# A change to a kernel

A Trainium2 kernel in raw Bass. Each change is traced through the code before it is run; then its result is given, and at the end why.

## The inputs

From the reference program:

~~~python
kernel_name = 'mk_adaln_attn_ffn_d1_seqx_r4_ac83b5'
~~~

The reference program's inputs, by name, type and shape:

~~~text
x: float32 [2, 1024, 256]
cond_8: float32 [2, 8]
L0_cond_W_base: float32 [256, 256]
L0_cond_b_base: float32 [256]
L0_cond_As: float32 [8, 16, 256]
L0_cond_Bs: float32 [8, 256, 16]
L0_attn_in_proj_w: float32 [1024, 256]
L0_attn_out_proj_w: float32 [256, 512]
L0_attn_conv_w_f: float32 [512, 4]
L0_attn_conv_b_f: float32 [512]
L0_attn_x_proj_w_f: float32 [48, 512]
L0_attn_dt_proj_w_f: float32 [512, 16]
L0_attn_dt_proj_b_f: float32 [512]
L0_attn_A_log_f: float32 [512, 16]
L0_attn_D_f: float32 [512]
L0_attn_conv_w_r: float32 [512, 4]
L0_attn_conv_b_r: float32 [512]
L0_attn_x_proj_w_r: float32 [48, 512]
L0_attn_dt_proj_w_r: float32 [512, 16]
L0_attn_dt_proj_b_r: float32 [512]
L0_attn_A_log_r: float32 [512, 16]
L0_attn_D_r: float32 [512]
L0_cond2_weight: float32 [8, 256, 256]
L0_cond2_mask: float32 [256, 256]
L0_cond2_bias: float32 [256]
L0_ffn_Wg: float32 [256, 8]
L0_ffn_bg: float32 [8]
L0_ffn_W1: float32 [8, 256, 1024]
L0_ffn_W2: float32 [8, 1024, 256]
L0_ffn_W3: float32 [8, 256, 1024]
~~~

## The kernel

This version passes the check below. Parts that the changes do not touch are left out, as marked.

~~~python
from contextlib import ExitStack
import numpy as np
import concourse.bass as bass
from concourse import mybir
F = mybir.dt.float32
I32 = mybir.dt.int32
U32 = mybir.dt.uint32
ALU = mybir.AluOpType
ACT = mybir.ActivationFunctionType
AX = mybir.AxisListType
NB, T, C = 2, 1024, 256
DI, NS, RK, KC = 512, 16, 16, 4
XD = RK + 2 * NS
E, H = 8, 1024
NTT = NB * T // 128
NT = (2 * NB * T + E * 127) // 128
PAD = KC - 1
NQ, NA = 2 * NB, 2 * NTT
# ... lines 19 to 60 stand in the diff
RT = {name: k + 1 for k, name in enumerate(ROUTE)}
def build(nc, d, out):
    ctx = ExitStack()
    with ctx:
        def sb(name, shape, dt=F):
            return ctx.enter_context(nc.sbuf_tensor(name, shape, dt))
        def sem(name):
            return ctx.enter_context(nc.semaphore("s_" + name))
        class Arena:
            def __init__(self, tensor):
                self.tensor, self.at = tensor, 0
            def view(self, *shape):
                n = int(np.prod(shape))
                v = self.tensor[:, self.at:self.at + n]
                self.at += n
                if len(shape) == 1:
                    return v
                names = [f"d{i}" for i in range(len(shape))]
                return v.rearrange(f"p ({' '.join(names)}) -> p {' '.join(names)}", **dict(zip(names[1:], shape[1:])))
        Y = [ctx.enter_context(nc.psum_tensor(f"ps_y{j}", [128, TH], F)) for j in range(2)]
        DU = ctx.enter_context(nc.psum_tensor("ps_du", [128, TH], F))
        U = ctx.enter_context(nc.psum_tensor("ps_u", [128, TH], F))
# ... lines 83 to 106 stand in the diff
        wmT = sb("wmT", [128, NB, 2, C])
        bb = sb("bb", [128, 2])
        ipT = sb("ipT", [128, 2, 2 * DI])
        opT = sb("opT", [128, 4, C])
        cw = sb("cw", [128, 2, 4, KC])
        cb = sb("cb", [128, 2, 4])
# ... lines 113 to 125 stand in the diff
        mi = sb("mi", [128, NTT, E], U32)
        warmed = sb("warmed", [128, 1])
# ... lines 128 to 131 left out
        HB = [slice(0, 512), slice(512, 1024)]
        QUARTERS = [slice(k * 128, k * 128 + 128) for k in range(4)]
# ... lines 134 to 155 left out
        l_w0, l_x0, l_ip, l_w, l_w2c, l_x, l_rc = (sem("l_" + n) for n in ("w0", "x0", "ip", "w", "w2c", "x", "rc"))
        l_late = sem("l_late")
# ... lines 158 to 164 stand in the diff
        l_w2 = [sem(f"l_w2_{k}") for k in range(NW)]
        l_xi = [sem(f"l_xi{k}") for k in range(3)]
        l_add = sem("l_add")
        W0, W1, WX, WL = 4 * 16, 8 * 16, 2 * 16, 4 * 16
        full = [sem(f"full{p}") for p in range(8)]
        freed = [sem(f"freed{p}") for p in range(8)]
        dv_bss, pe_wm, dv_wm, dv_An, ac_A, gp_dz, gp_pad, gp_dw = (
            sem(n) for n in ("bss", "pwm", "wm", "An", "A", "dz", "pad", "gdw"))
        ac_cv0, dv_cv, ac_xc, ac_sp, ac_se, ac_ln, gp_dt = (
            sem(n) for n in ("cv0", "cv", "xc", "sp", "se", "ln", "dt"))
# ... lines 175 to 186 stand in the diff
        dv_xw, pe_tx, ac_xT, pe_gu, ac_sg, dv_hm, pe_yy, ac_yo = (
            sem(n) for n in ("xw", "tx", "xT", "gu", "sg", "hm", "yy", "yo"))
        def whole(t):
            return t[tuple(slice(None) for _ in t.shape)]
        def unit(i):
            q, s = divmod(i, SL)
            return q, s // 32, s // 16 % 2, s % 16
        def width_at(q, th, m):
            return (8 * q + 4 * th + m) % KD
        def width_is_whole(e, k):
            if k < 2:
                e.wait_ge(gp_dt if k else dv_dt, 1)
# ... lines 199 to 207 stand in the diff
            return 8 * q + 4 * th + m + 1
        def has_x(e, q, m, h):
            if q == 0 and h == 0:
                e.wait_ge(ac_xc, m + 1)
# ... lines 212 to 218 stand in the diff
            e.wait_ge(full[p], k)
            return p
        def is_read(e, name):
            p, k = place[name]
            e.wait_ge(freed[p], k)
        blk = ctx.enter_context(nc.Block())
        @blk.tensor
        def _(e):
            def take(name, banks):
                p = min(banks, key=lambda c: taken[c])
                taken[p] = len(place) + 1
                if turns[p]:
                    e.wait_ge(freed[p], turns[p])
                turns[p] += 1
                place[name] = (p, turns[p])
                return p
            def is_free(name):
                p, k = place[name]
                e.wait_ge(freed[p], k)
# ... lines 238 to 254 left out
            def x_rows(q, h, banks, ks=(0, 1, 2, 3)):
                if ks[0] == 0:
                    take(("xd", q, h), banks)
                p = place["xd", q, h][0]
                for k in ks:
                    has_x(e, q, k, h)
                    t = e.matmul(PS[p][0:XD, :], xpT[:, q % 2, k, :], xc[q % 2][:, k, HB[h]], start=(k == 0),
                                 stop=(k == 3))
                if ks[-1] == 3:
                    t.then_inc(full[p], 1)
            def conv(q, m, h, ks, banks):
# ... lines 266 to 277 stand in the diff
            def step_width(q, th, m, banks):
                is_free(("xd", q, th))
# ... lines 280 to 339 left out
            def tile_lg(b, i):
                sT, p = tile_buffers(b, i)[3], place["XT", b, i][0]
                e.wait_ge(ac_XT, TILE_NO[b, i] + 1)
# ... lines 343 to 391 stand in the diff
                    e.wait_ge(dv_hc, owned(i))
                    e.matmul(Y[0][:, :], ident[:, :], hc[:, i % NP, 0, :], start=False, stop=True).then_inc(pe_y, 1)
                    return
# ... lines 395 to 401 stand in the diff
                e.matmul(PS[7][:, 0:C], xp[:, 0, PAD:PAD + 128], xp[:, 0, PAD:PAD + C], start=True, stop=True)
# ... lines 403 to 430 left out
            for p in range(2):
# ... lines 432 to 449 stand in the diff
                    in_proj(*IN_AT[i], side)
                if i in GATE_AT:
# ... lines 452 to 466 left out
            def last_x2(i):
# ... lines 468 to 471 left out
                e.matmul(PS[p][:, 0:C], ones_r, bias2, start=False, stop=True)
# ... lines 473 to 479 stand in the diff
                    out_block(1, 0, 1, both_side, (0, 1))
                if i >= LAG:
# ... lines 482 to 574 left out
        def _(e):
# ... lines 576 to 592 left out
            def first_conv(m):
                is_read(e, ("in", 0, m, 0))
                e.activation(xc[0][:, m, HB[0]], xp[:, m, 0:TH], ACT.Identity, bias=cb[:, 0, m:m + 1],
                             scale=cw[:, 0, m, 0:1]).then_inc(ac_cv0, 1)
            def first_silu(m):
                e.wait_ge(dv_cv, 3 * (m + 1))
                e.activation(xc[0][:, m, HB[0]], xc[0][:, m, HB[0]], ACT.Silu).then_inc(ac_xc, 1)
            def silu(q, m, h):
# ... lines 601 to 607 stand in the diff
                e.activation(xc[q % 2][:, m, HB[1 - h if q % 2 else h]], x, ACT.Silu,
                             bias=cb[:, q % 2, m:m + 1]).then_inc(freed[p], 1)
            def x_rows(q, h):
                p = is_full(e, ("xd", q, h))
                if q:
# ... lines 613 to 624 stand in the diff
                if k >= 2:
                    width_is_whole(e, k - 2)
                e.activation(sc1[:, m % 2, :], PS[p][:, :], ACT.Abs, bias=bias).then_inc(freed[p], 1)
# ... lines 628 to 642 left out
            def gate(b, h, m):
                p = is_full(e, ("z", b, h, m))
                loaded[0] = "silu"
                if (b, h) == (1, 0):
# ... lines 647 to 694 stand in the diff
                st, sX, sB, sT = tile_buffers(b, i)
                p = is_full(e, ("XT", b, i))
# ... lines 697 to 710 left out
                first_conv(m)
# ... lines 712 to 718 stand in the diff
            first_ln()
# ... lines 720 to 734 stand in the diff
                        step_width(q, th, 2 * pr + w)
                if i - 4 in STEP_AT:
# ... lines 737 to 801 left out
        def _(e):
            def first_conv(m, k):
# ... lines 804 to 808 left out
                e.scalar_tensor_tensor(acc, xp[:, m, k:k + TH], cw[:, 0, m, k:k + 1], acc, ALU.mult,
                                       ALU.add).then_inc(dv_cv, 1)
            def second_weights(b):
# ... lines 812 to 863 stand in the diff
                e.wait_ge(ac_ev, nth_sum(2 * b + 1, 1 - h, m))
                e.tensor_tensor(ya[:, m, HB[h]], ya[:, m, HB[h]], PS[p][:, :], ALU.mult).then_inc(freed[p], 1)
# ... lines 866 to 876 left out
            def tile(b, i):
                st, sX, sB, sT = tile_buffers(b, i)
# ... lines 879 to 921 left out
            e.tensor_tensor(dt[:, 0, :], dt[:, 0, :], sc1[:, 0, :], ALU.add).then_inc(dv_dt, 1)
            for p in range(2, 4):
# ... lines 924 to 935 stand in the diff
            for m in (3, 2):
# ... lines 937 to 951 left out
            def column(v, n):
                return v.rearrange("p (a o) -> p a o", o=1).to_broadcast([128, NA, n])
            for i in range(4, TPB):
# ... lines 955 to 960 stand in the diff
            e.wait_ge(l_rc, 16)
            e.tensor_tensor(oh, iot.rearrange("p (o a) e -> p o a e", o=1).to_broadcast([128, 2, NTT, E]),
# ... lines 963 to 1029 left out
            def scale(i):
# ... lines 1031 to 1042 left out
            for i in range(NT):
                if i + 1 < NT:
                    scale(i + 1)
                hidden(i, 0)
# ... lines 1047 to 1088 stand in the diff
            e.tensor_tensor(dgw, ident[:, :].rearrange("p (o f) -> p o f", o=1).to_broadcast([128, NB * E, 128]),
                            condb[:, :, :].rearrange("p b (g o) -> p (b g) o", o=1).to_broadcast([128, NB * E, 128]),
                            ALU.mult).then_inc(gp_dw, 1)
            def step_widths(q, th, pr):
                k = 8 * q + 4 * th + 2 * pr
                e.wait_ge(ac_sp, k + 2)
                e.wait_ge(ac_ln, k + 2)
                e.dma_start(dt[:, k % KD:k % KD + 2, :], sc1[:, :, :], accum_op=ALU.add).then_inc(l_dt, 16)
# ... lines 1097 to 1105 stand in the diff
                product(i)
            e.wait_ge(dv_rt, RT["cmp"])
# ... lines 1108 to 1145 left out
        def _(e):
            for dst, k in ((wrep, "wrep"), (bst, "BsT"), (asm, "As2"), (wbT, "WbT")):
                e.dma_start(whole(dst), d[k]).then_inc(l_w0, 16)
# ... lines 1149 to 1155 stand in the diff
            e.dma_start(out[NB * T:, :], xp[:, 0, PAD:PAD + C]).then_inc(l_dump, 16)
            e.dma_start(ya.rearrange("p a (g f) -> p (a g) f", g=2), d["w2c"]).then_inc(l_w2c, 16)
# ... lines 1158 to 1160 left out
            def keep_rows(q, h):
                if q == 0:
                    is_read(e, ("xd", 0, h))
                    e.dma_start(bc_dram[0][:, HB[h]], xd[RK:XD, HB[h]]).then_inc(l_bc, 16)
                    return
# ... lines 1166 to 1184 stand in the diff
                e.wait_ge(ac_X, TILE_NO[b, i] + 1)
                e.dma_start(X_dram[tt * 128:tt * 128 + 128, :], sX).then_inc(l_st[st], 16)
# ... lines 1187 to 1215 stand in the diff
                    for b in range(NB):
# ... lines 1217 to 1229 left out
                    e.dma_start(rv.tensor[:, 0:rv.at], d["rc"]).then_inc(l_rc, 16)
# ... lines 1231 to 1258 left out
            for i in range(NW, NT):
                to = expert(i)
# ... lines 1261 to 1322 left out
~~~

## The check

Each version is built for the chip and then run in the instruction-level simulator with its race detector on. The run must end, and the outputs must be finite and agree with the reference within bounds. A version can fail by a data race, a semaphore race, a deadlock, NaN or inf, wrong values, a read of memory that it has not written, or a refusal by the build. The simulator fills memory that was never written with NaN and refuses most reads of bytes that still belong to an earlier tile.

## Change 1, to the kernel above

~~~diff
--- before.py
+++ after.py
@@ -19,42 +19,47 @@
 TPB = T // 128
 SL, TH = 64, T // 2
 NU = NQ * SL
-OWN = (3, 7, 11, 15, 19, 23, 27, 31)
-NR, ND, NH, NP, KD, LAG, EV, NW = 3, 3, 3, 4, 6, 2, 4, 3
+FIRST = 16
+OWN_FIRST, OWN = (3, 7, 11, 15), ()
+NRB, NRC, NH, NP, KD, LAG, EV, NW = 6, 6, 5, 4, 6, 2, 4, 3
 def at(q, s):
     return q * SL + s
-STEP_AT = {3: (0, 0, 1), 22: (0, 1, 0), 36: (0, 1, 1), 54: (1, 0, 0), at(1, 3): (1, 0, 1),
-           at(1, 22): (1, 1, 0), at(1, 36): (1, 1, 1), at(1, 42): (2, 0, 0), at(2, 1): (2, 0, 1),
-           at(2, 18): (2, 1, 0), at(2, 33): (2, 1, 1), at(2, 46): (3, 0, 0), at(2, 59): (3, 0, 1),
-           at(3, 8): (3, 1, 0), at(3, 27): (3, 1, 1)}
-CONV_SLOTS = {1: (24, 26, 30, 32, 38, 40, 44, 46),
-              2: (at(1, 10), at(1, 12), at(1, 16), at(1, 18), at(1, 24), at(1, 26), at(1, 30), at(1, 32)),
-              3: (at(1, 59), at(1, 61), at(2, 21), at(2, 23), at(2, 27), at(2, 29), at(2, 36), at(2, 38))}
-CONV_AT = {9 + 2 * m_: (0, m_, 1) for m_ in range(4)}
+STEP_AT = {3: (0, 0, 1), 19: (0, 1, 0), 25: (0, 1, 1), 46: (1, 0, 0), 51: (1, 0, 1),
+           at(1, 14): (1, 1, 0), at(1, 25): (1, 1, 1), at(1, 42): (2, 0, 0), at(1, 62): (2, 0, 1),
+           at(2, 14): (2, 1, 0), at(2, 25): (2, 1, 1), at(2, 38): (3, 0, 0), at(2, 51): (3, 0, 1),
+           at(3, 7): (3, 1, 0), at(3, 24): (3, 1, 1)}
+CONV_SLOTS = {1: (21, 22, 30, 31, 34, 35, 38, 39),
+              2: (at(1, 17), at(1, 18), at(1, 21), at(1, 22), at(1, 30), at(1, 31), at(1, 34), at(1, 35)),
+              3: (at(2, 1), at(2, 2), at(2, 5), at(2, 6), at(2, 17), at(2, 18), at(2, 21), at(2, 22))}
+CONV_AT = {i: (0, m_, 1) for m_, i in enumerate((9, 10, 12, 13))}
 CONV_AT |= {i: (q_, g // 2, g % 2) for q_, slots in CONV_SLOTS.items() for g, i in enumerate(slots)}
-XD_AT = {19: (0, 1), 50: (1, 0), 52: (1, 1), at(1, 38): (2, 0), at(1, 40): (2, 1), at(2, 42): (3, 0), at(2, 44): (3, 1)}
+XD_AT = {16: (0, 1), 41: (1, 0), 48: (1, 1), at(1, 38): (2, 0), at(1, 39): (2, 1), at(2, 30): (3, 0), at(2, 31): (3, 1)}
 AHEAD = 8
 KEEP_AT = {i + AHEAD + 1: q_ for i, (q_, h_) in XD_AT.items() if h_}
-X1_AT = {0: (0, 1, 0), 1: (0, 1, 1), 56: (1, 0, 0), 57: (1, 0, 1), 59: (1, 1, 0), 60: (1, 1, 1)}
+X1_AT = {0: (0, 1, 0), 1: (0, 1, 1), 54: (1, 0, 0), 55: (1, 0, 1), 61: (1, 1, 0), 62: (1, 1, 1)}
 IN_AT = {5 + m_: (0, m_, 1) for m_ in range(4)}
-IN_AT |= {i: (1, k // 2, k % 2) for k, i in enumerate((62, 63, at(1, 1), at(1, 2), at(1, 5), at(1, 6), at(1, 8), at(1, 9)))}
-GATE_AT = {at(1, 44): (0, 1, 0), at(1, 45): (0, 1, 1), at(1, 49): (0, 1, 2), at(1, 50): (0, 1, 3),
-           at(2, 3): (0, 0, 0), at(2, 4): (0, 0, 1), at(2, 8): (0, 0, 2), at(2, 9): (0, 0, 3),
+IN_AT |= {at(1, i): (1, k // 2, k % 2) for k, i in enumerate((0, 1, 3, 4, 6, 7, 8, 9))}
+GATE_AT = {at(1, 46): (0, 1, 0), at(1, 47): (0, 1, 1), at(1, 50): (0, 1, 2), at(1, 51): (0, 1, 3),
+           at(2, 46): (0, 0, 0), at(2, 47): (0, 0, 1), at(2, 54): (0, 0, 2), at(2, 55): (0, 0, 3),
            at(3, 30): (1, 1, 0), at(3, 31): (1, 1, 1), at(3, 35): (1, 1, 2), at(3, 36): (1, 1, 3)}
 GATES = list(GATE_AT.values())
-LATE_AT = {at(2, 57): 0, at(2, 61): 1, at(3, 6): 2, at(3, 10): 3}
+LATE_AT = {at(3, 2): 0, at(3, 3): 1, at(3, 4): 2, at(3, 5): 3}
 YG_AT = {g + 3: x for g, x in GATE_AT.items() if g + 3 < NU}
-XT_AT = {at(1, 56): (0, 1), at(2, 15): (0, 0), at(3, 42): (1, 1), at(3, 55): (1, 0)}
+XT_AT = {at(1, 56): (0, 1), at(2, 61): (0, 0), at(3, 42): (1, 1), at(3, 55): (1, 0)}
 XT_NO = {(0, 1): 2, (0, 0): 3, (1, 1): 4, (1, 0): 5}
-OUT_AT = {at(1, 55): (0, 1, 0), at(1, 56): (0, 1, 1), at(2, 14): (0, 0, 0), at(2, 15): (0, 0, 1),
-          at(3, 41): (1, 1, 0), at(3, 42): (1, 1, 1)}
-TILE_AT = {at(2, 49): (0, 4), at(2, 53): (0, 5), at(2, 62): (0, 6), at(3, 2): (0, 7),
-           at(3, 11): (0, 0), at(3, 15): (0, 1), at(3, 19): (0, 2), at(3, 23): (0, 3),
-           at(3, 46): (1, 4), at(3, 50): (1, 5), at(3, 54): (1, 6), at(3, 58): (1, 7)}
+OUT_AT = {at(1, 55): (0, 1, 0), at(1, 56): (0, 1, 1), at(2, 62): (0, 0, 0), at(2, 63): (0, 0, 1),
+          at(3, 40): (1, 1, 0), at(3, 41): (1, 1, 1)}
+TILE_AT = {at(2, 33): (0, 4), at(2, 34): (0, 5), at(3, 14): (0, 6), at(3, 15): (0, 7),
+           at(3, 19): (0, 0), at(3, 20): (0, 1), at(3, 46): (0, 2), at(3, 47): (0, 3),
+           at(3, 51): (1, 4), at(3, 52): (1, 5), at(3, 56): (1, 6), at(3, 57): (1, 7)}
 TILES = list(TILE_AT.values()) + [(1, i) for i in range(4)]
 TILE_NO = {x: k for k, x in enumerate(TILES)}
-def turned(q, th):
-    return not (q == NQ - 1 and th)
+DU_AT = {16 * g - 5 + j + (3 if g == 1 else g == 7): (g, j) for g in range(1, 16) for j in range(2)}
+CD_AT = {(slots[2 * m] - 4 if m < 2 else slots[2 * m - 3] + 7): (q_, m) for q_, slots in CONV_SLOTS.items() for m in range(4)}
+SCATTER_AT = {i_: (0, 0, k) for k, i_ in enumerate((7, 8, 9, 10))}
+SCATTER_AT |= {22 + k: (0, 1, k) for k in range(4)}
+SCATTER_AT |= {32 * c_ - 12 + 2 * k: (c_ // 2, c_ % 2, k) for c_ in range(2, 2 * NQ) for k in range(4)}
+ZERO_AT = {i_: (c_, 2 * k) for c_ in range(2) for k, i_ in enumerate(range(12 * c_, 12 * c_ + 8))}
 ROUTE = ["ed", "idx", "oh", "mm", "dn", "rc", "wt", "cs", "cf", "pa0", "sh", "pa1", "tl", "tend", "tst", "cmp", "pa2",
          "pt", "posf", "posi", "hi", "lo", "hif", "lof", "hit", "rhs", "hot0", "hot1", "hot2", "hot3",
          "tok", "inv", "tokf", "des0", "des1", "des"]
@@ -83,24 +88,28 @@
         DE = [ctx.enter_context(nc.psum_tensor(f"ps_de{k}", [128, TH], F)) for k in range(2)]
         P2 = [ctx.enter_context(nc.psum_tensor(f"ps{i}", [128, 512], F)) for i in range(2)]
         PS = Y + [DU, U] + DE + P2
+        S = [[DU, DE[0]], [U, DE[1]]]
         X_dram = nc.dram_tensor("X_scratch", (NB * T, C), F, kind="Internal").ap()
         bc_dram = nc.dram_tensor("bc_scratch", (NB * 2, 2 * NS, T), F, kind="Internal").ap()
-        arena = sb("arena", [128, 43 * T + 8 * PAD])
+        dg_dram = nc.dram_tensor("dg_scratch", (2, NS, 128 * (TH + 1)), F, kind="Internal").ap()
+        arena = sb("arena", [128, 43 * T + 8 * PAD + T])
         am = Arena(arena)
         X = [am.view(2, T) for _ in range(NB)]
         xp = am.view(4, T + 2 * PAD)
         xc = [am.view(4, T) for _ in range(2)]
         dt, ya = am.view(KD, TH), am.view(4, T)
         sc1, cdiag = am.view(2, TH), am.view(2, 4, 128)
-        ring = am.view(NR, 2, 2, TH)
-        dA, hh, hc = am.view(ND, TH), am.view(NH, 2, TH), am.view(NP, 2, TH)
-        duA, uA = am.view(TH), am.view(2, 2, TH)
+        rb, rc = am.view(NRB, TH), am.view(NRC, TH)
+        hh, hc = am.view(NH, 2, TH), am.view(NP, 2, TH)
+        duA, duT = am.view(2, TH), am.view(2, 4, 256)
+        du1 = ya[:, 2, :].rearrange("p (j t) -> p j t", j=2)
         zl = [xp[:, m, 0:TH] for m in range(4)]
+        held = cdiag.rearrange("p a (b k) f -> p a b (k f)", b=2)
         sTt = [xc[0][:, c, 2 * C:4 * C] for c in range(2)]
         dgw = hc.rearrange("p a j t -> p (a j t)")[:, 0:NB * E * 128].rearrange("p (k f) -> p k f", f=128)
         xd = am.view(T)
         xd, rows = xd[0:XD, :], xd[64:65, 0:128 + C + E]
-        first = Arena(ring.rearrange("p a b n t -> p (a b n t)"))
+        first = Arena(rb.rearrange("p a t -> p (a t)"))
         asm, bst, bss, wbT = first.view(C), first.view(C), first.view(NB, C), first.view(2, C)
         ident = sb("ident", [128, 128])
         wrep = sb("wrep", [128, NB])
@@ -113,13 +122,12 @@
         xpT = sb("xpT", [128, 2, 4, XD])
         dtT = sb("dtT", [RK, 2, DI])
         dtb = sb("dtb", [128, 2, 4])
-        Al = sb("Al", [128, 2, 4, NS])
         An = sb("An", [128, 2, 4, NS])
         wg = sb("wg", [128, 2, E])
         b2c = sb("b2c", [128, 2])
         condb = sb("condb", [128, NB, E])
         wbot = sb("wbot", [128, NB, 2, C])
-        stg = sb("stg", [128, 2, 3, C])
+        stg = sb("stg", [128, 2, C])
         hlast = sb("hlast", [128, 4, NS])
         diag = sb("diag", [128, 2, 128])
         mx = sb("mx", [128, NTT, E])
@@ -158,7 +166,9 @@
         l_dump, l_bc = sem("l_dump"), sem("l_bc")
         l_dt = sem("l_dt")
         l_cd, l_D = [sem(f"l_cd{k}") for k in range(2)], sem("l_D")
-        l_ring = [sem(f"l_ring{k}") for k in range(NR)]
+        l_rb = [sem(f"l_rb{k}") for k in range(NRB)]
+        l_rcs = [sem(f"l_rcs{k}") for k in range(NRC)]
+        l_zero, l_dg, gp_zero = sem("l_zero"), sem("l_dg"), sem("zero")
         l_st = [sem(f"l_st{k}") for k in range(2 + 4)]
         l_lx = [sem(f"l_lx{k}") for k in range(4)]
         l_w13 = [sem(f"l_w13_{k}") for k in range(NW)]
@@ -175,12 +185,11 @@
         ac_dA, dv_du, gp_du, dv_u, gp_u, dv_sA, dv_sB, ac_hl, gp_hc, pe_y = (
             sem(n) for n in ("dA", "du", "gdu", "u", "gu_", "sA", "sB", "hl", "hc", "y"))
         dv_hc, dv_hl = sem("dhc"), sem("dhl")
-        ac_dc = sem("dc")
         dv_dt, gp_u0 = sem("ddt"), sem("gu0")
         gp_ei, ac_rw = sem("gei"), sem("arw")
         pe_last = sem("ylast")
         pe_D, ac_ev = (sem(n) for n in ("D", "ev"))
-        ac_yT, pe_back = sem("yT"), sem("back")
+        pe_u = sem("pu")
         ac_z = sem("z")
         ac_X, ac_XT, pe_lg, dv_mx, dv_lg, gp_sB = (sem(n) for n in ("X", "XT", "lg", "mx", "lgt", "gsB"))
         dv_rt, ac_ex, pe_rx, pe_inv = (sem(n) for n in ("rt", "ex", "rx", "inv"))
@@ -199,9 +208,19 @@
             else:
                 e.wait_ge(l_dt, 16 * (k // 2))
         def own(i):
-            return i % 32 in OWN
+            return i in OWN_FIRST if i < FIRST else i % 32 in OWN
         def owned(i):
-            return i // 32 * len(OWN) + sum(k <= i % 32 for k in OWN)
+            return sum(own(k) for k in range(i + 1))
+        def rb_has(e, i):
+            e.wait_ge(l_rb[i % NRB], 16 * (i // NRB + 1))
+        def rc_has(e, i):
+            e.wait_ge(l_rcs[i % NRC], 16 * (i // NRC + 1))
+        def made(i):
+            return i - FIRST + 1
+        def cd_of(q, m):
+            return duT[:, 1, :, :].rearrange("p k (a f) -> p k a f", a=2)[:, :, m % 2, :] if q == 0 and m >= 2 else cdiag[:, m % 2, :, :]
+        def du_of(g):
+            return du1 if g == 1 else duA
         def cols_of(q, th):
             return slice(th * TH, th * TH + TH) if q % 2 == 0 else slice(T - th * TH - TH, T - th * TH)
         def nth_sum(q, th, m):
@@ -212,7 +231,7 @@
             else:
                 is_read(e, ("cv", q, m, 1 - h if q % 2 else h))
         def tile_buffers(b, i):
-            return i % 2, stg[:, i % 2, 0, :], stg[:, i % 2, 1, :], stg[:, i % 2, 2, :]
+            return i % 2, held[:, i % 2, 0, :], held[:, i % 2, 1, :], stg[:, i % 2, :]
         place, turns, taken, early_turns = {}, [0] * 8, [0] * 8, []
         def is_full(e, name):
             p, k = place[name]
@@ -266,12 +285,12 @@
                 if ks[0] == 0:
                     for half in range(2):
                         is_free(("in", q // 2, m, half))
-                    e.wait_ge(l_cd[m % 2], 16 * (2 * q + m // 2 + 1))
+                    e.wait_ge(l_cd[m % 2], 16 * (2 * q + m // 2 + 1) if q else 32)
                     take(("cv", q, m, h), banks)
                 p = place["cv", q, m, h][0]
                 for k in ks:
                     f = (2 * PAD - k if q % 2 else k) + h * 512
-                    t = e.matmul(PS[p][:, :], cdiag[:, m % 2, k, :], xp[:, m, f:f + 512], start=(k == 0),
+                    t = e.matmul(PS[p][:, :], cd_of(q, m)[:, k, :], xp[:, m, f:f + 512], start=(k == 0),
                                  stop=(k == KC - 1))
                 if ks[-1] == KC - 1:
                     t.then_inc(full[p], 1)
@@ -343,49 +362,27 @@
                 for k in range(2):
                     e.matmul(PS[p][:, 0:E], sT[:, k * 128:k * 128 + 128], wg[:, k, :], start=(k == 0), stop=False)
                 e.matmul(PS[p][:, 0:E], ones_r, bgr, start=False, stop=True).then_inc(pe_lg, 1)
-            def turn_back(i):
-                qe, the, pre, _ = unit(i - 16)
-                for j in range(2):
-                    e.wait_ge(ac_yT, nth_sum(qe, the, 2 * pre + j))
-                    for part in QUARTERS:
-                        t = e.transpose(Y[j][:, part], ya[:, 2 * pre + j, cols_of(qe, the)][:, part], ident[:, :])
-                    t.then_inc(pe_back, 1)
-            def add_blocks(q, th, j, src, stop):
-                if not turned(q, th):
-                    return e.matmul(Y[j][:, :], ident[:, :], src, start=False, stop=stop)
-                for part in QUARTERS:
-                    t = e.matmul(Y[j][:, part], src[:, part], ident[:, :], start=False, stop=stop, is_transpose=True,
-                                 skip_group_check=True)
-                return t
             def first_sum(i, j):
                 q, th, pr, n = unit(i)
                 m = 2 * pr + j
                 if i >= 16:
                     qe, the, pre, _ = unit(i - 16)
-                    if turned(qe, the):
+                    if qe == 3 and the:
+                        e.wait_ge(dv_lg, 2 * pre + j + 1)
+                    else:
                         e.wait_ge(ac_ev, nth_sum(qe, the, 2 * pre + j))
-                    else:
-                        e.wait_ge(dv_lg, 2 * pre + j + 1)
                 e.wait_ge(l_D, 16 * (i // 16 + 1))
                 has_x(e, q, m, th)
-                if turned(q, th):
-                    for k, part in enumerate(QUARTERS):
-                        t = e.matmul(Y[j][:, part], xc[q % 2][:, m, HB[th]][:, part], diag[:, j, :], start=(k == 0),
-                                     stop=False, skip_group_check=True)
-                else:
-                    t = e.matmul(Y[j][:, :], diag[:, j, :], xc[q % 2][:, m, HB[th]], start=True, stop=False)
-                t.then_inc(pe_D, 1)
+                e.matmul(Y[j][:, :], diag[:, j, :], xc[q % 2][:, m, HB[th]], start=True, stop=False).then_inc(pe_D, 1)
             def add(i):
                 q, th, pr, n = unit(i)
-                if n == 0 and i >= 16 and turned(*unit(i - 16)[:2]):
-                    turn_back(i)
                 for j in range(2):
                     m = 2 * pr + j
                     if n == 0:
                         first_sum(i, j)
                     if n == 5 + j and q % 2:
                         e.wait_ge(ac_ev, nth_sum(q - 1, 1 - th, m))
-                        add_blocks(q, th, j, ya[:, m, cols_of(q, th)], False)
+                        e.matmul(Y[j][:, :], ident[:, :], ya[:, m, cols_of(q, th)], start=False, stop=False)
                 e.wait_ge(gp_hc, i + 1)
                 if i == NU - 1:
                     e.matmul(Y[1][:, :], ident[:, :], hc[:, i % NP, 1, :], start=False, stop=True).then_inc(pe_last, 1)
@@ -395,7 +392,7 @@
                 if own(i):
                     e.wait_ge(dv_hc, owned(i))
                 for j in range(2):
-                    t = add_blocks(q, th, j, hc[:, i % NP, j, :], n == 15)
+                    t = e.matmul(Y[j][:, :], ident[:, :], hc[:, i % NP, j, :], start=False, stop=(n == 15))
                 t.then_inc(pe_y, 1)
             e.wait_ge(gp_dz, 1)
             for _ in range(5):
@@ -432,18 +429,20 @@
                 e.wait_ge(freed[p], turns[p])
             def side_work(i):
                 side = both_side
+                if i in DU_AT:
+                    turn_du(*DU_AT[i], side)
                 for w in range(2):
                     if i - w in STEP_AT:
                         q, th, pr = STEP_AT[i - w]
                         step_width(q, th, 2 * pr + w, side)
+                if i - 1 in CONV_AT:
+                    conv(*CONV_AT[i - 1], (2, 3), side)
+                if i - 1 in XD_AT:
+                    x_rows(*XD_AT[i - 1], side, (2, 3))
                 if i in CONV_AT:
                     conv(*CONV_AT[i], (0, 1), side)
-                if i - 1 in CONV_AT:
-                    conv(*CONV_AT[i - 1], (2, 3), side)
                 if i in XD_AT:
                     x_rows(*XD_AT[i], side, (0, 1))
-                if i - 1 in XD_AT:
-                    x_rows(*XD_AT[i - 1], side, (2, 3))
                 if i in X1_AT:
                     x1(*X1_AT[i], side)
                 if i in IN_AT:
@@ -473,7 +472,34 @@
                 for k in range(2):
                     t = e.transpose(PS[p][:, C + k * 128:C + k * 128 + 128], X[1][:, k, cols], ident[:, :])
                 t.then_inc(full[p], 1)
+            def turn_du(g, j, banks):
+                e.wait_ge(gp_du, g + 1)
+                p = take(("du", g, j), banks)
+                for k in range(4):
+                    t = e.transpose(PS[p][:, QUARTERS[k]], du_of(g)[:, j, QUARTERS[k]], ident[:, :])
+                t.then_inc(full[p], 1)
+            def make_u(i):
+                g, k_ = i // 16, i - 2
+                if i == FIRST:
+                    e.wait_ge(dv_u, FIRST)
+                e.wait_ge(dv_sA, k_ + 1)
+                e.wait_ge(dv_sB, k_ + 1)
+                if own(k_):
+                    e.wait_ge(dv_hc, owned(k_))
+                for j in range(2):
+                    is_free(("du", g, j))
+                rb_has(e, i)
+                for j in range(2):
+                    for k in range(4):
+                        t = e.matmul(S[i % 2][j][:, QUARTERS[k]], duT[:, g % 2, k, j * 128:j * 128 + 128],
+                                     rb[:, i % NRB, QUARTERS[k]], start=True, stop=True)
+                t.then_inc(pe_u, 1)
             for i in range(NU + LAG):
+                if FIRST <= i < NU - 2:
+                    if i == FIRST:
+                        make_u(i)
+                        make_u(i + 1)
+                    make_u(i + 2)
                 if i < NU:
                     side_work(i)
                 if i == NU:
@@ -601,7 +627,7 @@
                 p = is_full(e, ("cv", q, m, h))
                 if q >= 2:
                     e.wait_ge(pe_D, 8 * (q - 1))
-                    e.wait_ge(dv_du, 4 * (q - 1))
+                    e.wait_ge(dv_du, 1)
                     e.wait_ge(gp_du, 4 * (q - 1))
                 x = PS[p][:, ::-1] if q % 2 else PS[p][:, :]
                 loaded[0] = "silu"
@@ -613,12 +639,14 @@
                     e.wait_ge(l_bc, 16 * q + 16)
                     for m in range(4):
                         is_full(e, ("dt", q - 1, 1, m))
+                    e.wait_ge(l_dg, 64 * (2 * (q - 1) + h + 1))
                 e.activation(xd[:, HB[h]], PS[p][0:XD, :], ACT.Copy).then_inc(freed[p], 1)
             def step_width(q, th, m):
                 k = 8 * q + 4 * th + m
                 if k >= KD:
                     e.wait_ge(ac_dA, 16 * ((k - KD) // 2) + 16)
-                    e.wait_ge(gp_du if m % 2 else dv_du, (k - KD) // 2 + 1)
+                    e.wait_ge(dv_du, 1)
+                    e.wait_ge(gp_du, (k - KD) // 2 + 1)
                 p = is_full(e, ("dt", q, th, m))
                 bias = dtb[:, q % 2, m:m + 1]
                 e.activation(dt[:, width_at(q, th, m), :], PS[p][:, :], ACT.Relu, bias=bias).then_inc(ac_sp, 1)
@@ -647,48 +675,62 @@
                     e.activation(zl[m], PS[p][:, :], ACT.Silu).then_inc(freed[p], 1)
                 else:
                     e.activation(PS[p][:, :], PS[p][:, :], ACT.Silu).then_inc(ac_z, 1)
+            def keep_du(g, j):
+                if g == 1:
+                    for m in (2, 3):
+                        is_full(e, ("cv", 0, m, 1))
+                if g >= 2:
+                    e.wait_ge(l_zero, 16 * len(ZERO_AT))
+                if g >= 3:
+                    e.wait_ge(pe_u, made(16 * (g - 2) + 15))
+                p = is_full(e, ("du", g, j))
+                e.activation(duT[:, g % 2, :, j * 128:j * 128 + 128], PS[p][:, :].rearrange("p (k d) -> p k d", k=4),
+                             ACT.Copy).then_inc(freed[p], 1)
             def decay(i):
                 q, th, pr, n = unit(i)
                 if n == 0:
                     for j in range(2):
                         width_is_whole(e, 8 * q + 4 * th + 2 * pr + j)
                 logs_too()
+                if i >= NH:
+                    e.wait_ge(gp_hc, i - NH + 1)
+                    if own(i - NH):
+                        e.wait_ge(dv_sB, i - NH + 1)
+                    if (i - NH) % SL < 32:
+                        e.wait_ge(ac_hl, (i - NH) // SL * 32 + (i - NH) % SL + 1)
                 for j in (1, 0):
                     m = 2 * pr + j
-                    if j and i >= 2:
-                        e.wait_ge(dv_sA, i - 1)
-                    if not j and i >= ND:
-                        e.wait_ge(dv_sB, i - ND + 1)
-                    t = e.activation(DE[i % 2][:, :] if j else dA[:, i % ND, :], dt[:, width_at(q, th, m), :], ACT.Exp,
-                                     scale=An[:, q % 2, m, n:n + 1])
+                    to = hh[:, i % NH, j, :]
+                    if j and i < FIRST:
+                        if i >= 2:
+                            e.wait_ge(dv_sA, i - 1)
+                        to = DE[i % 2][:, :]
+                    t = e.activation(to, dt[:, width_at(q, th, m), :], ACT.Exp, scale=An[:, q % 2, m, n:n + 1])
                 t.then_inc(ac_dA, 1)
-                if n == 0 and i:
-                    e.wait_ge(dv_u, i)
-                    e.activation(DU[:, :], dt[:, width_at(q, th, 2 * pr), :], ACT.Copy).then_inc(ac_dc, 1)
             def keep_last(i):
                 q, th, pr, n = unit(i)
                 e.wait_ge(dv_sB, i + 1)
                 j = 1 if own(i) else 0
                 e.activation(hlast[:, 2 * pr + j:2 * pr + 2, n], hh[:, i % NH, j:2, TH - 1], ACT.Copy).then_inc(ac_hl, 1)
-            def evac_turned(i):
+            def evac(i):
                 q, th, pr, n = unit(i)
                 e.wait_ge(pe_y, i + 1)
                 if q == 0 and th == 0:
                     is_full(e, ("wb", NB - 1))
+                    if pr:
+                        for j in range(2):
+                            is_full(e, ("du", 1, j))
                 elif q == 2:
                     for mo in range(2):
                         is_full(e, ("o", 0, 0, mo))
                 for j in range(2):
-                    e.activation(ya[:, 2 * pr + j, cols_of(q, th)], Y[j][:, :], ACT.Copy).then_inc(ac_yT, 1)
-            def evac(i):
-                q, th, pr, n = unit(i)
-                for j in range(2):
-                    e.wait_ge(pe_back, nth_sum(q, th, 2 * pr + j))
                     e.activation(ya[:, 2 * pr + j, cols_of(q, th)], Y[j][:, ::-1], ACT.Copy).then_inc(ac_ev, 1)
             def tile(b, i):
                 st, sX, sB, sT = tile_buffers(b, i)
                 p = is_full(e, ("x2", b, i))
-                if st < 2 and TILE_NO[b, i] >= 2:
+                if TILE_NO[b, i] < 2:
+                    is_full(e, ("cv", NQ - 1, 3, 1))
+                else:
                     e.wait_ge(l_st[st], 32 * (TILE_NO[b, i] // 2))
                 e.activation(sX, PS[p][:, 0:C], ACT.Copy).then_inc(ac_X, 1)
             def tile_T(b, i):
@@ -712,7 +754,7 @@
             for m in range(4):
                 first_silu(m)
             x_rows(0, 0)
-            e.activation(An[:, :, :, :], Al[:, :, :, :], ACT.Exp).then_inc(ac_A, 1)
+            e.activation(An[:, :, :, :], An[:, :, :, :], ACT.Exp).then_inc(ac_A, 1)
             for m in range(2):
                 step_width(0, 0, m)
             step_exp(0, 0, 0)
@@ -720,15 +762,14 @@
             e.wait_ge(dv_An, 1)
             for i in range(NU):
                 if i == EV + 15:
-                    evac_turned(15)
+                    evac(15)
                 decay(i)
-                if i == EV + 15:
-                    evac(15)
                 if i >= 2 and unit(i - 2)[1] == 0:
                     keep_last(i - 2)
                 if i > EV + 15 and (i - EV) % 16 == 15 and i - EV < at(3, 32):
-                    evac_turned(i - EV)
                     evac(i - EV)
+                if i - 2 in DU_AT:
+                    keep_du(*DU_AT[i - 2])
                 for w in range(2):
                     if i - 2 - w in STEP_AT:
                         q, th, pr = STEP_AT[i - 2 - w]
@@ -812,52 +853,58 @@
                 p = is_full(e, ("wb", b))
                 e.tensor_tensor(wbot[:, b, :, :].rearrange("p k o -> p (k o)"), X[1][:, 0, 0:512], PS[p][:, :],
                                 ALU.mult).then_inc(freed[p], 1)
-            def du(i):
-                q, th, pr, n = unit(i)
-                width_is_whole(e, 8 * q + 4 * th + 2 * pr)
-                has_x(e, q, 2 * pr, th)
-                w = dt[:, width_at(q, th, 2 * pr), :]
-                if i:
-                    e.wait_ge(ac_dc, i // 16)
-                    w = DU[:, :]
-                e.tensor_tensor(DU[:, :], w, xc[q % 2][:, 2 * pr, HB[th]], ALU.mult).then_inc(dv_du, 1)
+            def first_du():
+                width_is_whole(e, 0)
+                has_x(e, 0, 0, 0)
+                e.tensor_tensor(DU[:, :], dt[:, 0, :], xc[0][:, 0, HB[0]], ALU.mult).then_inc(dv_du, 1)
             def u(i):
-                turn = i // 2
-                e.wait_ge(dv_du, i // 16 + 1)
+                e.wait_ge(dv_du, 1)
                 if i:
                     e.wait_ge(dv_sB, i)
                 if i and own(i - 1):
                     e.wait_ge(dv_hc, owned(i - 1))
-                e.wait_ge(l_ring[turn % NR], 32 * (turn // NR + 1))
-                e.tensor_tensor(U[:, :], DU[:, :], ring[:, turn % NR, 0, i % 2, :], ALU.mult).then_inc(dv_u, 1)
-            def scans(i):
+                rb_has(e, i)
+                e.tensor_tensor(U[:, :], DU[:, :], rb[:, i % NRB, :], ALU.mult).then_inc(dv_u, 1)
+            def second_scan(i):
                 q, th, pr, n = unit(i)
                 e.wait_ge(ac_dA, i + 1)
-                if i == 0:
+                if i >= FIRST:
+                    e.wait_ge(pe_u, made(i))
+                elif i == 0:
                     e.wait_ge(gp_u0, 1)
                 else:
                     e.wait_ge(gp_u, i // 2 + 1)
-                if i >= NH:
-                    e.wait_ge(gp_hc, i - NH + 1)
-                x = i % 32
                 if th:
-                    e.wait_ge(ac_hl, 32 * q + (x + 1 if x >= NH else 32 + x - NH + 1))
-                elif x >= NH:
-                    e.wait_ge(ac_hl, 32 * q + x - NH + 1)
-                e.tensor_tensor_scan(hh[:, i % NH, 1, :], DE[i % 2][:, :], uA[:, i // 2 % 2, i % 2, :],
-                                     hlast[:, 2 * pr + 1, n:n + 1] if th else 0.0, ALU.mult, ALU.add).then_inc(dv_sA, 1)
-                e.wait_ge(dv_u, i + 1)
-                e.tensor_tensor_scan(U[:, :] if own(i) else hh[:, i % NH, 0, :], dA[:, i % ND, :], U[:, :],
+                    e.wait_ge(ac_hl, 32 * q + i % 32 + 1)
+                h = hh[:, i % NH, :, :]
+                decay, x = (DE[i % 2][:, :], h[:, 1, :]) if i < FIRST else (h[:, 1, :], S[i % 2][1][:, :])
+                e.tensor_tensor_scan(h[:, 1, :], decay, x, hlast[:, 2 * pr + 1, n:n + 1] if th else 0.0, ALU.mult,
+                                     ALU.add).then_inc(dv_sA, 1)
+            def first_input(i):
+                return U if i < FIRST else S[i % 2][0]
+            def first_scan(i):
+                q, th, pr, n = unit(i)
+                h = hh[:, i % NH, :, :]
+                e.wait_ge(ac_dA, i + 1)
+                if th:
+                    e.wait_ge(ac_hl, 32 * q + i % 32 + 1)
+                if i < FIRST:
+                    e.wait_ge(dv_u, i + 1)
+                else:
+                    e.wait_ge(pe_u, made(i))
+                x = first_input(i)
+                e.tensor_tensor_scan(x[:, :] if own(i) else h[:, 0, :], h[:, 0, :], x[:, :],
                                      hlast[:, 2 * pr, n:n + 1] if th else 0.0, ALU.mult, ALU.add).then_inc(dv_sB, 1)
             def own_product(i):
                 q, th, pr, n = unit(i)
-                turn = i // 2
+                h0 = first_input(i)
                 e.wait_ge(dv_sB, i + 1)
                 if th == 0:
-                    e.tensor_copy(hlast[:, 2 * pr, n:n + 1], U[:, TH - 1:TH]).then_inc(dv_hl, 1)
+                    e.tensor_copy(hlast[:, 2 * pr, n:n + 1], h0[:, TH - 1:TH]).then_inc(dv_hl, 1)
+                rc_has(e, i)
                 if i >= NP:
                     e.wait_ge(pe_y, i - NP + 1)
-                e.tensor_tensor(hc[:, i % NP, 0, :], U[:, :], ring[:, turn % NR, 1, i % 2, :], ALU.mult).then_inc(dv_hc, 1)
+                e.tensor_tensor(hc[:, i % NP, 0, :], h0[:, :], rc[:, i % NRC, :], ALU.mult).then_inc(dv_hc, 1)
             def gated(b, h, m):
                 p = place["z", b, h, m][0]
                 e.wait_ge(ac_z, GATES.index((b, h, m)) + 1)
@@ -924,12 +971,14 @@
                 if early_turns[p]:
                     e.wait_ge(freed[p], early_turns[p])
             for i in range(NU):
-                if i % 16 == 0:
-                    du(i)
-                u(i)
+                if i == 0:
+                    first_du()
+                if i < FIRST:
+                    u(i)
                 if i == 0:
                     second_weights(0)
-                scans(i)
+                second_scan(i)
+                first_scan(i)
                 if own(i):
                     own_product(i)
                 small_work(i)
@@ -955,6 +1004,8 @@
                 is_read(e, ("XT", 1, i))
             for i in range(4):
                 is_read(e, ("lg", i))
+            for k in range(2):
+                e.wait_ge(l_st[k], 32 * 6)
             e.tensor_tensor(ed, mx[:, :, 1], mx[:, :, 0], ALU.subtract).then_inc(dv_rt, 1)
             e.tensor_copy(idxf, mi[:, :, 0:2]).then_inc(dv_rt, 1)
             after("idx")
@@ -1047,42 +1098,56 @@
                 hidden(i, 1)
         @blk.gpsimd
         def _(e):
-            def du(turn):
-                q, th, pr, n = unit(2 * turn)
-                m = 2 * pr + 1
-                width_is_whole(e, 8 * q + 4 * th + m)
-                has_x(e, q, m, th)
-                if turn:
-                    e.wait_ge(gp_u, turn)
-                e.tensor_tensor(duA, dt[:, width_at(q, th, m), :], xc[q % 2][:, m, HB[th]], ALU.mult).then_inc(gp_du, 1)
+            def first_du():
+                width_is_whole(e, 1)
+                has_x(e, 0, 1, 0)
+                e.tensor_tensor(duA[:, 1, :], dt[:, 1, :], xc[0][:, 1, HB[0]], ALU.mult).then_inc(gp_du, 1)
+            def du(g):
+                q, th, pr, n = unit(16 * g)
+                k = width_at(q, th, 2 * pr)
+                width_is_whole(e, 8 * q + 4 * th + 2 * pr)
+                for j in range(2):
+                    has_x(e, q, 2 * pr + j, th)
+                if g == 1:
+                    is_full(e, ("wb", NB - 1))
+                elif g == 2:
+                    e.wait_ge(gp_u, 8)
+                else:
+                    for j in range(2):
+                        is_full(e, ("du", g - 1, j))
+                e.tensor_tensor(du_of(g), dt[:, k:k + 2, :], xc[q % 2][:, 2 * pr:2 * pr + 2, HB[th]],
+                                ALU.mult).then_inc(gp_du, 1)
             def u(turn):
-                if turn % 8 == 0:
-                    du(turn)
-                e.wait_ge(gp_du, turn // 8 + 1)
-                e.wait_ge(l_ring[turn % NR], 32 * (turn // NR + 1))
-                if turn >= 2:
-                    e.wait_ge(dv_sA, 2 * turn - 2)
+                e.wait_ge(gp_du, 1)
+                for w in range(2):
+                    rb_has(e, 2 * turn + w)
                 if turn == 0:
                     for j, done in enumerate((gp_u0, gp_u)):
-                        e.tensor_tensor(uA[:, 0, j, :], duA, ring[:, 0, 0, j, :], ALU.mult).then_inc(done, 1)
+                        e.tensor_tensor(hh[:, j, 1, :], duA[:, 1, :], rb[:, j, :], ALU.mult).then_inc(done, 1)
                     return
-                e.tensor_tensor(uA[:, turn % 2, :, :], duA.rearrange("p (o t) -> p o t", o=1).to_broadcast([128, 2, TH]),
-                                ring[:, turn % NR, 0, :, :], ALU.mult).then_inc(gp_u, 1)
+                kept = 2 * turn + 1 - NH
+                if kept >= 0:
+                    e.wait_ge(ac_hl, kept + 1)
+                    e.wait_ge(gp_hc, kept + 1)
+                at_ = [(2 * turn + w) % NH for w in range(2)]
+                r = 2 * turn % NRB
+                to = hh[:, at_[0]:at_[0] + 2, 1, :] if at_[0] < at_[1] else hh[:, at_[0]::-at_[0], 1, :]
+                e.tensor_tensor(to, duA[:, 1:2, :].to_broadcast([128, 2, TH]), rb[:, r:r + 2, :], ALU.mult).then_inc(gp_u, 1)
             def product(i):
-                turn = i // 2
                 e.wait_ge(dv_sA if own(i) else dv_sB, i + 1)
                 if i == 0:
                     is_full(e, ("wb", NB - 1))
-                e.wait_ge(l_ring[turn % NR], 32 * (turn // NR + 1))
+                rc_has(e, i)
                 if i >= NP:
                     e.wait_ge(pe_y, i - NP + 1)
                 if own(i):
-                    e.tensor_tensor(hc[:, i % NP, 1, :], hh[:, i % NH, 1, :], ring[:, turn % NR, 1, i % 2, :],
+                    e.tensor_tensor(hc[:, i % NP, 1, :], hh[:, i % NH, 1, :], rc[:, i % NRC, :],
                                     ALU.mult).then_inc(gp_hc, 1)
                     return
-                c = ring[:, turn % NR, 1, i % 2, :].rearrange("p (o t) -> p o t", o=1).to_broadcast([128, 2, TH])
+                c = rc[:, i % NRC, :].rearrange("p (o t) -> p o t", o=1).to_broadcast([128, 2, TH])
                 e.tensor_tensor(hc[:, i % NP, :, :], hh[:, i % NH, :, :], c, ALU.mult).then_inc(gp_hc, 1)
             e.memset(xp[:, 0, PAD:PAD + C], 0.0).then_inc(gp_dz, 1)
+            e.memset(duT[:, 0, :, :], 0.0).then_inc(gp_zero, 1)
             e.memset(xp[:, :, 0:PAD], 0.0)
             e.memset(xp[:, :, PAD + T:], 0.0).then_inc(gp_pad, 1)
             e.wait_ge(l_w, W1)
@@ -1097,9 +1162,12 @@
             e.wait_ge(ac_sp, 2)
             e.wait_ge(ac_ln, 1)
             e.tensor_tensor(dt[:, 1, :], dt[:, 1, :], sc1[:, 1, :], ALU.add).then_inc(gp_dt, 1)
+            first_du()
             u(0)
             for i in range(NU):
-                if i % 2 == 0 and i + 2 < NU:
+                if i % 16 == 10 and i + 6 < NU:
+                    du(i // 16 + 1)
+                if i % 2 == 0 and i + 2 < FIRST:
                     u(i // 2 + 1)
                 if i - 5 in STEP_AT:
                     step_widths(*STEP_AT[i - 5])
@@ -1149,7 +1217,7 @@
             for dst, k in ((bb, "bb"), (X[0], "xT0")):
                 e.dma_start(whole(dst), d[k]).then_inc(l_x0, 16)
             e.dma_start(whole(ipT), d["ipT"]).then_inc(l_ip, 16)
-            for dst, k in ((cw, "cw"), (cb, "cb"), (xpT, "xpT"), (dtT, "dtT"), (dtb, "dtb"), (Al, "Al"),
+            for dst, k in ((cw, "cw"), (cb, "cb"), (xpT, "xpT"), (dtT, "dtT"), (dtb, "dtb"), (An, "Al"),
                            (ident, "ident"), (condb, "condb")):
                 e.dma_start(whole(dst), d[k]).then_inc(l_w, 16)
             e.wait_ge(gp_dz, 1)
@@ -1166,19 +1234,49 @@
                 for half in range(2):
                     is_read(e, ("xd", q, half))
                 e.dma_start(bc_dram[q], xd[RK:XD, :]).then_inc(l_bc, 16)
-            def ring_load(turn):
-                q, th, n2 = turn // 32, turn // 16 % 2, turn % 8
+            def load_b(i):
+                q, th, pr, n = unit(i)
+                if i < FIRST:
+                    e.wait_ge(l_bc, 16)
+                else:
+                    e.wait_ge(l_dg, 64 * (2 * q + th + 1))
+                if i < NRB:
+                    e.wait_ge(dv_wm, NB)
+                elif i - NRB < FIRST:
+                    e.wait_ge(dv_u, i - NRB + 1)
+                    e.wait_ge(gp_u, (i - NRB) // 2 + 1)
+                else:
+                    e.wait_ge(pe_u, made(i - NRB))
+                if i < FIRST:
+                    src = bc_dram[0:1, n, HB[0]].to_broadcast([128, TH])
+                else:
+                    src = dg_dram[th, n, 0:128 * TH].rearrange("(p t) -> p t", t=TH)
+                e.dma_start(rb[:, i % NRB, :], src).then_inc(l_rb[i % NRB], 16)
+            def load_c(i):
+                q, th, pr, n = unit(i)
                 e.wait_ge(l_bc, 16 * (q + 1) + (16 if q or th else 0))
-                if turn >= NR:
-                    e.wait_ge(gp_hc, 2 * (turn - NR) + 2)
-                    if owned(2 * (turn - NR) + 1):
-                        e.wait_ge(dv_hc, owned(2 * (turn - NR) + 1))
+                if i >= NRC:
+                    e.wait_ge(gp_hc, i - NRC + 1)
+                    if own(i - NRC):
+                        e.wait_ge(dv_hc, owned(i - NRC))
+                e.dma_start(rc[:, i % NRC, :], bc_dram[q:q + 1, NS + n, HB[th]].to_broadcast([128, TH])).then_inc(
+                    l_rcs[i % NRC], 16)
+            def put_zeros(c, n):
+                e.wait_ge(gp_zero, 1)
+                to = dg_dram[c, n:n + 2, 0:128 * TH].rearrange("n (p t) -> p n t", t=TH)
+                src = duT[:, 0, 0:2, :].rearrange("p k d -> p (k d)").rearrange("p (o t) -> p o t", o=1)
+                e.dma_start(to, src.to_broadcast([128, 2, TH])).then_inc(l_zero, 16)
+            def put_diagonals(q, th, k):
+                is_read(e, ("xd", q, th))
+                if q == 0:
+                    e.wait_ge(l_zero, 16 * (8 + 8 * th))
                 else:
-                    e.wait_ge(dv_wm, NB)
-                for w in range(2):
-                    e.dma_start(ring[:, turn % NR, w, :, :],
-                                bc_dram[q:q + 1, w * NS + 2 * n2:w * NS + 2 * n2 + 2, HB[th]].to_broadcast(
-                                    [128, 2, TH])).then_inc(l_ring[turn % NR], 16)
+                    last = 64 * (q - 1) + 32 * th + 31
+                    for i_ in range(last - NRB + 1, last + 1):
+                        rb_has(e, i_)
+                to = dg_dram[th].rearrange("n (p f) -> n p f", f=TH + 1)[:, :, k * 128]
+                src = xd[RK:RK + NS, th * TH + k * 128:th * TH + k * 128 + 128]
+                e.dma_start(to, src, allow_slow_non_contiguous=True).then_inc(l_dg, 16)
             def store(b, i):
                 st, sX, sB, sT = tile_buffers(b, i)
                 tt = b * TPB + i
@@ -1187,29 +1285,34 @@
                 is_read(e, ("x2", b, i))
                 e.dma_start(out[tt * 128:tt * 128 + 128, :], sB).then_inc(l_st[st], 16)
             def conv_diag(q, m):
-                if m >= 2:
-                    is_full(e, ("cv", q, m - 2, 1))
-                elif q:
-                    is_full(e, ("cv", q - 1, m + 2, 1))
-                e.dma_start(cdiag[:, m % 2, :, :], d["cd"][q % 2, m]).then_inc(l_cd[m % 2], 16)
+                if q:
+                    is_full(e, ("cv", q, m - 2, 1) if m >= 2 else ("cv", q - 1, m + 2 if q > 1 else m, 1))
+                e.dma_start(cd_of(q, m), d["cd"][q % 2, m]).then_inc(l_cd[m % 2], 16)
             def sum_diag(g):
                 if g:
                     e.wait_ge(pe_D, 2 * g)
                 e.dma_start(diag[:, :, :], d["dd"][g // 4 % 2, g % 2]).then_inc(l_D, 16)
             keep_rows(0, 0)
             for i in range(NU + AHEAD):
-                if i < NU and i % 2 == 0:
-                    ring_load(i // 2)
+                if i == 0:
+                    load_b(0)
+                    load_b(1)
+                if i + 2 < NU:
+                    load_b(i + 2)
+                if i < NU:
+                    load_c(i)
+                if i in ZERO_AT:
+                    put_zeros(*ZERO_AT[i])
+                if i in SCATTER_AT:
+                    put_diagonals(*SCATTER_AT[i])
                 if i == 0:
                     sum_diag(0)
-                    for m in range(2):
+                    for m in range(4):
                         conv_diag(0, m)
                 elif i % 16 == 8 and i < NU - 16:
                     sum_diag(i // 16 + 1)
-                if i + 1 in CONV_AT:
-                    q, m, h = CONV_AT[i + 1]
-                    if h == (q == 0) and (q or m >= 2):
-                        conv_diag(q, m)
+                if i in CD_AT:
+                    conv_diag(*CD_AT[i])
                 if i in KEEP_AT:
                     keep_rows(KEEP_AT[i], 1)
                 if i == 4:
~~~

### Trace

1. The diff, hunk by hunk.
 - Constants and schedules: FIRST=16; NRB=NRC=6; NH=5; STEP/CONV/XD/X1/IN/GATE/LATE/XT/OUT/TILE slots move; new DU_AT, CD_AT, SCATTER_AT, ZERO_AT.
 - Tensors: `S` pairs DU/DE0 and U/DE1; `dg_dram`; arena +T; `ring`, `dA`, `uA` go; `rb`, `rc`, `duT`, `du1` (in ya), `held` (in cdiag) come; `Al` goes, `stg` shrinks.
 - Semaphores: l_rb, l_rcs, l_zero, l_dg, gp_zero, pe_u in; l_ring, ac_dc, ac_yT, pe_back out.
 - PE: turned sums go; `turn_du` and `make_u` come; conv picks `cd_of`.
 - ACT: decay writes hh, `keep_du`, one `evac`, tile waits.
 - DVE: scans in place from S; wait on l_st before routing.
 - Pool: `du(g)`, `u` only for i<16, zero memset.
 - SP: load_b, load_c, zeros, diagonals, conv_diag.

2. Space. Arena views in units of T: X 4, xp 4 (+24), xc 8, dt 3, ya 4, sc1 1, cdiag 1, rb 3, rc 3, hh 5, hc 4, duA 1, duT 2, xd 1, which is 44T+24 and equals the new size. Per partition +4096 B for the arena, -4096 B for stg, -512 B for Al: the total shrinks.

3. Does the diagonal scatter stay in bounds and land correctly? Row p, block k goes to flat p*513+k*128. In the `(p t)` view with t=512 that is row p, column k*128+p; the maximum, 127*513+384=65535, is the last zeroed element. `make_u` then multiplies duT block k by diag(B), giving du*B. Correct.

4. Are zeros, scatters and loads ordered?
 - `put_zeros` runs at SP trips 0..7 and 12..19. Scatter c=0 (7..10) waits l_zero 128 and c=1 (22..25) waits 256, exactly what has been issued.
 - load_b(16) waits l_dg 64 at SP trip 14, load_b(32) waits 128 at trip 30, and load_b(64) waits 192 at 62, after scatters 52..58. No later scatter is in flight at those waits, so the shared-semaphore hazard of the Trainium skill's DMA page does not arise.
 - For q>=1 the scatter waits for the last six rb loads of the earlier use. Closed.

5. The handover at i=16. make_u(16) overwrites DU and DE0 after dv_u 16, dv_sA 15 and dv_sB 15. make_u(17) overwrites U and DE1 after sA 16, sB 16 and dv_hc owned(15)=4, which covers own_product(15). Later make_u(i+2) waits for both scans of i, and the scans of i+1 use the other two banks, so PE and DVE stay off the same bank. Four start=True matmuls in a bank clear bits only, and nothing accumulates there.

6. `keep_du` and `turn_du`. g=1: Pool du(1) at trip 10, after step_widths at trip 8; PE turns at 14 and 15; ACT keeps at 16 and 17. make_u(16) at PE trip 16 waits for ACT trip 17, whose decay(17) needs only product(12), hence pe_y 9. It proceeds. duT[:,1] still holds the q=0 conv diagonals, and keep_du(1) waits for cv(0,2,1) and cv(0,3,1). duT[:,0] is the zero source, and keep_du(2) waits l_zero 256. Middle, g=7: turn at 108, 109 and keep at 110, 111; make_u(112) at PE trip 110. Last, g=15: du at Pool 234, turn at 235, 236. All are reachable.

7. Step widths. Groups 4 and 5 are the closest, at 46 and 51. Group 5 reuses slot 4, whose group 2 decays end at 47; ACT writes at 53. Its l_dt wait needs Pool trip 51, which needs product(50), hence pe_y 47, from PE trip 48. The log's exact trip is in a left-out line; nothing printed contradicts it.

8. conv_diag: the four q=0 DMAs bring each l_cd to 32, and conv waits 32. q=1 then waits 48 and 64. conv_diag(1,0) waits for cv(0,0,1), the right last reader. `held` starts at tile slot 161, after the last conv at at(2,22)=150, with a wait on cv(3,3,1). Closed.

9. The removed turn. One `evac` now writes `ya[..., cols_of(q, th)]` from `Y[j][:, ::-1]`, the same values as turn, turn back and reverse gave. First trip: ACT trip 19 evacuates group 0 before decay(19); it needs pe_y 16, from add(15) at PE trip 17. add(16), at PE trip 18, waits for it. Fine. Group 1 writes ya[:,2:4] and waits for du(1,j) full, protecting du1.

10. A middle trip of evac, now at q=2. The lines are `elif q == 2:` / `for mo in range(2): is_full(e, ("o", 0, 0, mo))`. Group 8 is i=128..143. The ACT condition `(i - EV) % 16 == 15` with EV=4 gives ACT trip 147. The name ("o",0,0,mo) belongs to the out block listed in OUT_AT, now `at(2, 62): (0, 0, 0), at(2, 63): (0, 0, 1)`, that is PE trips 190 and 191. In the passing version these were at(2,14)=142 and at(2,15)=143, before 147.

11. Can PE get from 146 to 190 while ACT is held at trip 147? At PE trip 146, add(144) has n=0 and calls first_sum, where i-16=128 gives qe=2, the=0. The new code takes the else branch: `e.wait_ge(ac_ev, nth_sum(qe, the, 2 * pre + j))`, with value 8*2+0+0+1=17. Only `evac` increments ac_ev; groups 0 to 7 leave it at 16. The seventeenth comes from evac(143), behind the ("o",0,0) wait. So PE at 146 waits for ACT at 147, and ACT waits for PE at 190.

12. Might the full[p] wait be met sooner by another use of the bank? `is_full` waits for the turn number recorded in `place` at that take, so every use of the bank up to and including the out block must finish. The gate for (0,0) also moved, to at(2,46)=174, so ya still holds the first batch's ungated sum at 147; that wait guards live data, and no other printed line satisfies it. Some out_block call lines are left out, but OUT_AT is the printed schedule.

13. Weighing. The diagonal path, the PSUM handover and the new rings close. The cycle in steps 10 and 11 holds on every schedule: ACT stops in evac(143), PE stops in add(144), and the others run dry behind them. No race or bad read was found ahead of it. The forecast is a deadlock in the third quarter of the scan.

Verdict before the run: it deadlocks (chance of passing: 4 in 100).

### Result

The version deadlocked.

~~~text
DeadlockException: Deadlock detected!
simulate(): machine quiescent with 5 timeline(s) still parked — deadlock:
  Core 0: PE waits for ACT, ACT waits for PE.
  Core 0: PE is stuck at I-2911 (EventSemaphore, just before kernel.py:376): s_ev (Sem198) is 16 and must be >= 17. ACT I-8710 (Activation, kernel.py:727) would add 1, but comes 1 instruction after I-8709, where ACT is stuck; 11 more instructions would add to it.
  Core 0: ACT is stuck at I-8709 (EventSemaphore, just before kernel.py:727): s_full7 (Sem156) is 47 and must be >= 60. PE I-2990 (Matmult, kernel.py:293) would add 1, but comes 59 instructions after I-2911, where PE is stuck; 35 more instructions would add to it.
  Core 0: SP is stuck at I-15413 (DMACopy, kernel.py:1294): s_D (Sem197) is 18 and must be >= 20. PE I-2912 (Matmult, kernel.py:376) would add 1, but comes 1 instruction after I-2911, where PE is stuck; 13 more instructions would add to it.
  Core 0: DVE is stuck at I-11191 (EventSemaphore, just before kernel.py:881): s_dA (Sem180) is 148 and must be >= 149. ACT I-8719 (Activation, kernel.py:708) would add 1, but comes 7 instructions after I-8709, where ACT is stuck; 107 more instructions would add to it.
  Core 0: PL is stuck at I-13344 (DMACopy, kernel.py:1161): s_ln (Sem178) is 20 and must be >= 22. ACT I-8713 (Activation, kernel.py:670) would add 1, but comes 3 instructions after I-8709, where ACT is stuck; 11 more instructions would add to it.
~~~

## Trying a fix

Steps 10 and 11 found it: PE waits for `s_ev` 17 and has 16, while ACT, one instruction before that increment, waits for `s_full7` 60 and has 47. The `OUT_AT` move set it off; gates, reload and output must precede PE trip 146.

~~~diff
--- before.py
+++ after.py
@@ -41,12 +41,12 @@
 IN_AT |= {at(1, i): (1, k // 2, k % 2) for k, i in enumerate((0, 1, 3, 4, 6, 7, 8, 9))}
 GATE_AT = {at(1, 46): (0, 1, 0), at(1, 47): (0, 1, 1), at(1, 50): (0, 1, 2), at(1, 51): (0, 1, 3),
-           at(2, 46): (0, 0, 0), at(2, 47): (0, 0, 1), at(2, 54): (0, 0, 2), at(2, 55): (0, 0, 3),
+           at(1, 63): (0, 0, 0), at(2, 0): (0, 0, 1), at(2, 3): (0, 0, 2), at(2, 4): (0, 0, 3),
            at(3, 30): (1, 1, 0), at(3, 31): (1, 1, 1), at(3, 35): (1, 1, 2), at(3, 36): (1, 1, 3)}
 GATES = list(GATE_AT.values())
 LATE_AT = {at(3, 2): 0, at(3, 3): 1, at(3, 4): 2, at(3, 5): 3}
 YG_AT = {g + 3: x for g, x in GATE_AT.items() if g + 3 < NU}
-XT_AT = {at(1, 56): (0, 1), at(2, 61): (0, 0), at(3, 42): (1, 1), at(3, 55): (1, 0)}
+XT_AT = {at(1, 56): (0, 1), at(2, 8): (0, 0), at(3, 42): (1, 1), at(3, 55): (1, 0)}
 XT_NO = {(0, 1): 2, (0, 0): 3, (1, 1): 4, (1, 0): 5}
-OUT_AT = {at(1, 55): (0, 1, 0), at(1, 56): (0, 1, 1), at(2, 62): (0, 0, 0), at(2, 63): (0, 0, 1),
+OUT_AT = {at(1, 55): (0, 1, 0), at(1, 56): (0, 1, 1), at(2, 7): (0, 0, 0), at(2, 8): (0, 0, 1),
           at(3, 40): (1, 1, 0), at(3, 41): (1, 1, 1)}
 TILE_AT = {at(2, 33): (0, 4), at(2, 34): (0, 5), at(3, 14): (0, 6), at(3, 15): (0, 7),
~~~

Gates at 127, 128, 131 and 132 give `YG_AT` 130, 131, 134 and 135; outputs at 135 and 136 precede ACT trip 147. They fit among steps at 126 and 127, convolutions at 129, 130, 133 and 134, and turns at 139 and 140. `GATES` and `XT_NO` keep their order. The remaining risk is a left-out wait that likely ties a gate or reload to another trip, or a later fault hidden behind trip 147. Chance of passing: 56 in 100.

The patched version passed the check.

The pass confirms that the early output for (0,0) ends the cycle; the patched version was not run on a chip. It cures the fault and gives up the change's later slots for these gates, reload and output. That the reload "must precede PE trip 146" was a guess at left-out lines, as was calling `XT_AT` the reload. The output itself need only come before the wait in `add(144)` at that trip. No run tested the three moves apart.

## Why change 1 failed

The deciding rule, from the code, is that each engine meets its waits in program order, so a wait is met only by an increment that the other engine can reach first. Before the change `OUT_AT` had the (0,0) output at PE trips 142 and 143, ahead of the trips where the two engines now meet.

A chip would hang too: the Trainium skill's page on debugging hangs lists unsatisfiable semaphore waits as a cause (not run).

The trace in hindsight. Steps 10 and 11 decided it, and the run bore them out.

Step 6 is false in "decay(17) needs only product(12)": decay(17) also waits `ac_hl` >= 13, because 12 % 64 < 32. ACT's own earlier `keep_last(12)` supplies that, so the conclusion stands.

The value of `nth_sum` in step 11 follows from its printed body, `return 8 * q + 4 * th + m + 1`. Step 12's remark on what `ya` holds leans on left-out lines. The trace named no second fault. The patched version settles that neither the diagonal path nor the PSUM handover, both unchanged by the patch, fails this check.

To carry over. When a schedule table moves work that an in-order engine waits for, recompute the trip of that wait on the waiting engine, and check that the engine that does the work can reach the new trip without needing an increment that comes after the wait.
